# A change to a kernel

A Trainium2 kernel in Tile. Each change is traced through the code before it is run; then its result is given, and at the end why.

## The kernel

This version passes the check below.

~~~python
from collections import deque
from contextlib import ExitStack
from functools import partial
from itertools import count
import concourse.bass as bass
import concourse.tile as tile
from concourse import mybir
from concourse.masks import make_identity
from concourse._compat import with_exitstack
F32 = mybir.dt.float32
U16 = mybir.dt.uint16
AF = mybir.ActivationFunctionType
ALU = mybir.AluOpType
AX = mybir.AxisListType
PSUM = bass.MemoryType.PSUM
DRAM = bass.MemoryType.DRAM
@with_exitstack
def tile_conv_knn_mamba(ctx: ExitStack, tc: tile.TileContext, w: dict, out: bass.AP):
    nc = tc.nc
    x = w["x"]
    NB, C, H, W = x.shape
    L = H * W
    WS = 8
    NN = WS * WS
    K = 9
    KO = K - 1
    NQ = H // WS
    NW = W // WS
    NP = NW // 2
    Q = 512
    QH = Q // 2
    QJ = Q // 128
    O = w["L0_conv_ew"].shape[1]
    NS = w["L1_conv_A_log"].shape[2]
    R = w["L1_conv_dt_w"].shape[1]
    D = w["L1_conv_dt_w"].shape[2]
    NL = w["L1_conv_ln_g"].shape[0]
    NT = w["L1_conv_conv_w"].shape[1]
    HALO = NT - 1
    CB = 64
    NB3 = D // CB
    NPR = NS // 2
    EPS = 1e-5
    assert C == 96 and O == 2 * C and D == 2 * C and WS * W == Q and D == 128 + CB and NN == CB
    const = ctx.enter_context(tc.tile_pool(name="const", bufs=1))
    dram1 = ctx.enter_context(tc.tile_pool(name="dram1", bufs=1, space=DRAM))
    dram = ctx.enter_context(tc.tile_pool(name="dram", bufs=3, space=DRAM))
    ident = const.tile([128, 128], F32, name="ident")
    make_identity(nc, ident)
    cmat = const.tile([C, C], F32, name="cmat")
    nc.vector.tensor_scalar(cmat, ident[:C, :C], -1.0 / C, None, ALU.add)
    node = const.tile([NN, 1], F32, name="node")
    nc.gpsimd.iota(node, pattern=[[0, 1]], base=0, channel_multiplier=1, allow_small_or_imprecise_dtypes=True)
    minus_node = const.tile([NN, 1], F32, name="minus_node")
    nc.vector.tensor_scalar(minus_node, node, -1.0, None, ALU.mult)
    neg1 = const.tile([128, 1], F32, name="neg1")
    nc.vector.memset(neg1, -1.0)
    eps_t = const.tile([128, 1], F32, name="eps_t")
    nc.vector.memset(eps_t, EPS)
    NOH = 2
    ohs = []
    for i in range(NOH):
        oh = const.tile([128, 2, NN, KO], F32, name=f"oh{i}")
        for j in range(2):
            nc.vector.tensor_copy(
                oh[NN:128, j], ident[NN:128, NN:128].unsqueeze(2).to_broadcast([NN, NN, KO])
            )
        ohs.append(oh)
    NHS = 2
    own = const.tile([NN + 1, NN], F32, name="own")
    nc.vector.memset(own, -0.5)
    nc.vector.tensor_copy(own[:NN], ident[:NN, :NN])
    hss = []
    for i in range(NHS):
        hs = const.tile([NN + 1, NW, NN], F32, name=f"hs{i}")
        nc.vector.tensor_scalar(hs[:NN], ident[:NN, :NN].unsqueeze(1).to_broadcast([NN, NW, NN]), -1e30, None, ALU.mult)
        hss.append(hs)
    def load(name, shape, src):
        t = const.tile(shape, F32, name=name)
        nc.sync.dma_start(out=t, in_=src)
        return t
    def column(name, key, n=1):
        src = w[key].rearrange("(n p o) -> p n o", n=n, o=1)
        return load(name, [C, n, 1], src)
    def compact(name, src):
        t = const.tile([128, 2], F32, name=name)
        src = src.rearrange("(p o) -> p o", o=1)
        nc.scalar.dma_start(out=t[:, 0:1], in_=src[:128])
        for h in range(2):
            nc.scalar.dma_start(out=t[h * CB : (h + 1) * CB, 1:2], in_=src[128:])
        return t
    def rows(name, src, n):
        t = const.tile([128, 3, n], F32, name=name)
        nc.vector.memset(t, 0.0)
        nc.scalar.dma_start(out=t[:, 0, :], in_=src[:128])
        for h in range(2):
            nc.scalar.dma_start(out=t[h * CB : (h + 1) * CB, 1 + h, :], in_=src[128:])
        return t
    fc1T = load("fc1T", [C, C], w["L0_conv_fc1_w"])
    fc1_b, fc1_s, fc1_t = (column(f"fc1_{k}", f"L0_conv_fc1_{k}") for k in "bst")
    ewT = load("ewT", [C, 2, O], w["L0_conv_ew"].rearrange("(j p) o -> p j o", p=C))
    e_b, e_s, e_t = (compact(f"e{k}", w[f"L0_conv_e{k}"]) for k in "bst")
    fc2T = rows("fc2T", w["L0_conv_fc2_w"], C)
    fc2_b, fc2_s, fc2_t = (column(f"fc2_{k}", f"L0_conv_fc2_{k}") for k in "bst")
    with tc.tile_pool(name="scales", bufs=1) as sp:
        srow = sp.tile([128, C], F32, name="fc2_srow")
        nc.sync.dma_start(out=srow, in_=w["L0_conv_fc2_s"].unsqueeze(0).to_broadcast([128, C]))
        nc.vector.tensor_tensor(fc2T, fc2T, srow.unsqueeze(1).to_broadcast([128, 3, C]), ALU.mult)
    for bb, ss, tt in ((fc1_b, fc1_s, fc1_t), (e_b, e_s, e_t), (fc2_b, fc2_s, fc2_t)):
        nc.vector.tensor_tensor(bb, bb, ss, ALU.mult)
        nc.vector.tensor_tensor(bb, bb, tt, ALU.add)
    ewd = const.tile([C, O], F32, name="ewd")
    nc.vector.tensor_tensor(ewd, ewT[:, 0, :], ewT[:, 1, :], ALU.subtract)
    ew1 = ewT[:, 0, :]
    ew2 = ewT[:, 1, :]
    dup = ident.rearrange("p (h c) -> p h c", h=2)
    fold = const.tile([128, CB], F32, name="fold")
    nc.vector.tensor_tensor(fold, dup[:, 0], dup[:, 1], ALU.add)
    bsel = const.tile([128, NPR, 128], F32, name="bsel")
    nc.vector.tensor_copy(
        bsel.rearrange("k p (h c) -> k (p h) c", h=2),
        ident[:, R : R + NS].unsqueeze(2).to_broadcast([128, NS, CB]),
    )
    ones_cc = const.tile([C, C], F32, name="ones_cc")
    nc.vector.memset(ones_cc, 1.0)
    mhalf = const.tile([128, QJ], F32, name="mhalf")
    nc.vector.memset(mhalf, -0.5)
    NDA = 4
    das = [const.tile([128, NB3, Q], F32, name=f"da{i}") for i in range(NDA)]
    zeros = const.tile([128, NB3], F32, name="zeros")
    nc.vector.memset(zeros, 0.0)
    NHN = 2
    hns = []
    for i in range(NHN):
        t = const.tile([128, HALO + Q], F32, name=f"hn{i}")
        nc.vector.memset(t, 1.0)
        hns.append(t)
    dbls = []
    for i in range(2):
        t = const.tile([128, Q], F32, name=f"dbl{i}")
        nc.vector.memset(t, 1.0)
        dbls.append(t)
    conv_in, z_in, conv_b, xproj, dt_w, a_neg, dp_diag, out_w = ([] for _ in range(8))
    with tc.tile_pool(name="setup", bufs=2) as sp, tc.tile_pool(name="setup_ps", bufs=2, space=PSUM) as spp:
        for i in range(NL):
            iw = sp.tile([C, 2 * D], F32, tag="iw", name=f"in_w{i}")
            nc.scalar.dma_start(out=iw, in_=w["L1_conv_in_w"][i])
            g = sp.tile([C, 1], F32, tag="g", name=f"g{i}")
            nc.scalar.dma_start(out=g, in_=w["L1_conv_ln_g"][i].rearrange("(p o) -> p o", o=1))
            lb = sp.tile([C, C + 1], F32, tag="lb", name=f"lb{i}")
            nc.vector.memset(lb, 0.0)
            nc.scalar.dma_start(out=lb[:, C : C + 1], in_=w["L1_conv_ln_b"][i].rearrange("(p o) -> p o", o=1))
            gw = sp.tile([C, 2 * D], F32, tag="gw", name=f"gw{i}")
            nc.vector.tensor_scalar(gw, iw, g, None, ALU.mult)
            cm = sp.tile([C, C + 1], F32, tag="cm", name=f"cm{i}")
            nc.vector.memset(cm, 0.0)
            nc.vector.tensor_copy(cm[:, :C], cmat)
            pb = spp.tile([C + 1, 2 * D], F32, tag="pb", name=f"pb{i}")
            nc.tensor.matmul(pb, lhsT=cm, rhs=gw, start=True, stop=False)
            nc.tensor.matmul(pb, lhsT=lb, rhs=iw, start=False, stop=True)
            wz = const.tile([128, D], F32, name=f"z_in{i}")
            nc.vector.memset(wz, 0.0)
            nc.vector.tensor_copy(wz[: C + 1], pb[:, D:])
            z_in.append(wz)
            cw = sp.tile([C + 1, NT, D], F32, tag="cw", name=f"cw{i}")
            nc.scalar.dma_start(
                out=cw.rearrange("p k d -> p (k d)"),
                in_=w["L1_conv_conv_w"][i].rearrange("k d -> (k d)").unsqueeze(0).to_broadcast([C + 1, NT * D]),
            )
            wc = const.tile([128, NT, D], F32, name=f"conv_in{i}")
            nc.vector.memset(wc, 0.0)
            nc.vector.tensor_tensor(wc[: C + 1], cw, pb[:, :D].unsqueeze(1).to_broadcast([C + 1, NT, D]), ALU.mult)
            conv_in.append(wc)
            conv_b.append(compact(f"conv_b{i}", w["L1_conv_conv_b"][i]))
            xproj.append(rows(f"xproj{i}", w["L1_conv_xproj_w"][i], R + 2 * NS))
            out_w.append(rows(f"out_w{i}", w["L1_conv_out_w"][i], C))
            dw = const.tile([128, D], F32, name=f"dt_w{i}")
            nc.vector.memset(dw, 0.0)
            nc.scalar.dma_start(out=dw[:R], in_=w["L1_conv_dt_w"][i])
            nc.scalar.dma_start(out=dw[R + 2 * NS : R + 2 * NS + 1], in_=w["L1_conv_dt_b"][i].rearrange("(o d) -> o d", o=1))
            dt_w.append(dw)
            an = const.tile([128, NB3, NPR], F32, name=f"a{i}")
            for k in range(NB3):
                for h in range(2):
                    nc.scalar.dma_start(
                        out=an[h * CB : (h + 1) * CB, k, :],
                        in_=w["L1_conv_A_log"][i].rearrange("(k c) (n h) -> h k c n", c=CB, h=2)[h, k],
                    )
            nc.scalar.activation(an, an, AF.Exp)
            nc.vector.tensor_scalar(an, an, -1.0, None, ALU.mult)
            a_neg.append(an)
            dp = compact(f"dp{i}", w["L1_conv_Dp"][i])
            dd = const.tile([128, 2, 128], F32, name=f"dp_diag{i}")
            for j in range(2):
                nc.vector.tensor_scalar(dd[:, j, :], ident, dp[:, j : j + 1], None, ALU.mult)
            dp_diag.append(dd)
    gpT = load("gpT", [C, C], w["L1_conv_gp_w"])
    gp_b = column("gp_b", "L1_conv_gp_b")
    fusT = load("fusT", [C, 2, C], w["L1_conv_fus_w"].rearrange("(j p) o -> p j o", p=C))
    fus_b = column("fus_b", "L1_conv_fus_b")
    bn_g = column("bn_g", "L1_conv_bn_g")
    bn_b = column("bn_b", "L1_conv_bn_b")
    stats = const.tile([C, NB * NQ, nc.vector.BN_STATS_DIM], F32, name="stats")
    x1_d = [dram1.tile([C, L], F32, name=f"x1_d{b}") for b in range(NB)]
    o_d = [dram1.tile([C, L], F32, name=f"o_d{b}") for b in range(NB)]
    main = ExitStack()
    pr = main.enter_context(tc.tile_pool(name="ring", bufs=2))
    pb = main.enter_context(tc.tile_pool(name="ps_b", bufs=1, space=PSUM))
    pd = main.enter_context(tc.tile_pool(name="ps_d", bufs=1, space=PSUM))
    py = main.enter_context(tc.tile_pool(name="ps_y", bufs=1, space=PSUM))
    pm = main.enter_context(tc.tile_pool(name="ps_m", bufs=2, space=PSUM))
    seqs = {}
    between = deque()
    later = [[], []]
    late = []
    turn = count()
    unset = set(range(NDA))
    TABLE = object()
    means = {}
    gcs = {}
    NSEQ = 13
    def half(h):
        return slice(h * CB, (h + 1) * CB)
    closing, opening = [], []
    def apart(products, use):
        closing.append((products, use))
    def close_steps():
        while closing:
            products, use = closing.pop(0)
            opening.append(partial(use, products()))
    def open_steps():
        while opening:
            opening.pop(0)()
    nodes_of = {}
    chosen_of = {}
    def nearest(b, q):
        nm = f"{b}_{q}"
        xr = pr.tile([C, Q], F32, tag="seq", name=f"x_{nm}", bufs=NSEQ)
        seqs[b, q] = xr
        nc.sync.dma_start(out=xr, in_=x[b].rearrange("c h w -> c (h w)")[:, bass.ts(q, Q)])
        yield
        yield
        pf = pm.tile([C, Q], F32, tag="mm", name=f"pf_{nm}")
        nc.tensor.matmul(pf, lhsT=fc1T, rhs=xr, start=True, stop=True)
        y = pr.tile([C, Q], F32, tag="y0", name=f"y_{nm}")
        nodes_of[b, q] = y
        nc.scalar.activation(
            y.rearrange("p (w r c) -> p r w c", w=NW, r=WS),
            pf.rearrange("p (r w c) -> p r w c", r=WS, w=NW),
            AF.Identity,
            bias=fc1_b[:, 0, :],
            scale=fc1_s[:, 0, :],
        )
        yield
        sq = pr.tile([C, Q], F32, tag="sq", name=f"sq_{nm}")
        nc.gpsimd.tensor_tensor(sq, y, y, ALU.mult)
        yield
        ss = pm.tile([C, Q], F32, tag="mm", name=f"ss_{nm}")
        nc.tensor.matmul(ss, lhsT=ones_cc, rhs=sq, start=True, stop=True)
        nc.scalar.copy(sq[0:1], ss[0:1])
        ss_d = dram.tile([1, Q], F32, tag="ss_d", name=f"ssd_{nm}")
        nc.sync.dma_start(out=ss_d, in_=sq[0:1])
        r4 = pr.tile([128, 2, QJ], F32, tag="r4", name=f"r4_{nm}")
        nc.sync.dma_start(out=r4[:, 1], in_=ss_d.rearrange("o (p j) -> (o p) j", j=QJ))
        yield
        yield
        nc.gpsimd.tensor_scalar(r4[:, 0], r4[:, 1], 1e-24, None, ALU.max)
        nc.gpsimd.tensor_tensor(r4[:, 0], r4[:, 0], mhalf, ALU.pow)
        nc.gpsimd.tensor_tensor(r4[:, 1], r4[:, 1], r4[:, 0], ALU.mult)
        nc.gpsimd.tensor_tensor(r4[:, 1], r4[:, 1], r4[:, 0], ALU.mult)
        yield
        r4_d = dram.tile([2, Q], F32, tag="r4_d", name=f"r4d_{nm}")
        nc.sync.dma_start(out=r4_d.rearrange("t (p j) -> p t j", j=QJ), in_=r4[:, 0:2])
        rn = pr.tile([C, Q], F32, tag="rs", name=f"rn_{nm}")
        nc.sync.dma_start(out=rn, in_=r4_d[0:1, :].to_broadcast([C, Q]))
        hs = hss[(b * NQ + q) % NHS]
        nc.sync.dma_start(out=hs[NN : NN + 1].rearrange("o w j -> o (w j)"), in_=r4_d[1:2, :])
        yield
        yield
        xn = pr.tile([C, Q], F32, tag="xn", name=f"xn_{nm}", bufs=1)
        nc.gpsimd.tensor_tensor(xn, y, rn, ALU.mult)
        yield
        sc = pm.tile([128, NP, NN], F32, tag="mm", name=f"sc_{nm}")
        hs4 = hs.rearrange("k (p h) j -> k p h j", h=2)
        for h in range(2):
            nc.tensor.matmul(sc[half(h)], lhsT=own, rhs=hs4[:, :, h, :], start=True, stop=False)
            for p in range(NP):
                nodes = xn[:, bass.ts(2 * p + h, NN)]
                nc.tensor.matmul(sc[half(h), p, :], lhsT=nodes, rhs=nodes, start=False, stop=(p == NP - 1))
        scs = pr.tile([128, NP, NN], F32, tag="scs", name=f"scs_{nm}", bufs=1)
        nc.scalar.copy(scs, sc)
        yield
        idx = pr.tile([128, NP, KO], U16, tag="idx", name=f"idx_{nm}")
        for p in range(NP):
            m1 = pr.tile([128, KO], F32, tag="m1", name=f"m1_{nm}_{p}")
            nc.vector.max(m1, scs[:, p, :])
            nc.vector.max_index(idx[:, p, :], m1, scs[:, p, :])
            if p + 1 < NP:
                yield
        idx_d = dram.tile([NP, 128, KO], U16, tag="idx_d", name=f"idxd_{nm}")
        nc.sync.dma_start(out=idx_d.rearrange("p i k -> i p k"), in_=idx)
        chosen_of[b, q] = idx_d
    def edges(b, q):
        nm = f"{b}_{q}"
        y = nodes_of.pop((b, q))
        idx_d = chosen_of.pop((b, q))
        for hf in range(2):
            idb = pr.tile([NN, NP, NN * KO], U16, tag="idb", name=f"idb_{nm}_{hf}", bufs=1)
            nc.sync.dma_start(
                out=idb.rearrange("j w n -> j (w n)"),
                in_=idx_d.rearrange("(s p) i k -> s (p i k)", s=2)[hf : hf + 1].to_broadcast([NN, NP * NN * KO]),
            )
            yield
            for p in (1, 0):
                ohj = ohs[p][0:NN].rearrange("j w i k -> j w (i k)")
                numbers = idb[:, 2 * p : 2 * p + 2, :]
                if p == 0:
                    nc.gpsimd.tensor_scalar(ohj, numbers, node, None, ALU.is_equal)
                else:
                    nc.scalar.activation(ohj, numbers, AF.Abs, bias=minus_node)
                    nc.scalar.activation(ohj, ohj, AF.Relu, bias=1.0, scale=-1.0)
                yield
            vus = []
            for p in range(2):
                pv = pm.tile([128, 2, O], F32, tag="mm", name=f"pv_{nm}_{hf}_{p}")
                for h in range(2):
                    nodes = y[:, bass.ts(4 * hf + 2 * p + h, NN)]
                    nc.tensor.matmul(pv[0:NN, h, :], lhsT=nodes, rhs=ew2, start=True, stop=True)
                    nc.tensor.matmul(pv[NN:128, h, :], lhsT=nodes, rhs=ewd, start=True, stop=True)
                vu = pr.tile([128, 2, O], F32, tag="vu", name=f"vu_{nm}_{hf}_{p}")
                nc.scalar.copy(vu, pv)
                vus.append(vu)
                yield
            if hf == 0:
                hqa = pr.tile([128, Q], F32, tag="hqa", name=f"hqa_{nm}", bufs=1)
                hqb = pr.tile([128, QH], F32, tag="hqb", name=f"hqb_{nm}", bufs=1)
                hqa4 = hqa.rearrange("p (r w c) -> p w r c", r=WS, w=NW)
                hqb4 = hqb.rearrange("p (r w c) -> p w r c", r=WS, w=NP)
            for p in range(2):
                ohw = [ohs[p][:, h].rearrange("j i k -> j (i k)") for h in range(2)]
                at = next(turn) % NDA
                g3 = das[at]
                unset.add(at)
                for part in range(3):
                    t = pm.tile([128, Q], F32, tag="mm", name=f"t_{nm}_{hf}_{p}_{part}")
                    if part < 2:
                        nc.tensor.matmul(t, lhsT=vus[p][:, part, :128], rhs=ohw[part], start=True, stop=True)
                    else:
                        for h in range(2):
                            nc.tensor.matmul(
                                t[half(h)], lhsT=vus[p][:, h, 128:], rhs=ohw[h], start=True, stop=True
                            )
                    g = g3[:, part, :]
                    j = part // 2
                    nc.scalar.activation(g, t, AF.Gelu, bias=e_b[:, j : j + 1], scale=e_s[:, j : j + 1])
                    w2 = 2 * hf + p
                    later[1].append(
                        partial(
                            nc.vector.tensor_reduce,
                            hqb4[:, w2] if part == 2 else hqa4[:, 2 * w2 + part],
                            g.rearrange("p (r c k) -> p r c k", r=WS, k=KO),
                            AX.X,
                            ALU.max,
                        )
                    )
                if p == 0:
                    yield TABLE
            if hf == 1:
                t = pm.tile([128, Q], F32, tag="mm", name=f"ta_{nm}")
                nc.tensor.matmul(t, lhsT=ew1[:, :128], rhs=y, start=True, stop=True)
                sa = pr.tile([128, Q], F32, tag="sa", name=f"sa_{nm}", bufs=1)
                nc.scalar.activation(
                    sa.rearrange("p (r w c) -> p r w c", r=WS, w=NW),
                    t.rearrange("p (w r c) -> p r w c", r=WS, w=NW),
                    AF.Gelu,
                    bias=e_b[:, 0:1],
                    scale=e_s[:, 0:1],
                )
                t = pm.tile([128, QH], F32, tag="mm", name=f"tb_{nm}")
                y4 = y.rearrange("c (p h i) -> c h p i", h=2, i=NN)
                for h in range(2):
                    nc.tensor.matmul(t[half(h)], lhsT=ew1[:, 128:], rhs=y4[:, h], start=True, stop=True)
                sb = pr.tile([128, QH], F32, tag="sb", name=f"sb_{nm}", bufs=1)
                nc.scalar.activation(
                    sb.rearrange("p (r w c) -> p r w c", r=WS, w=NP),
                    t.rearrange("p (w r c) -> p r w c", r=WS, w=NP),
                    AF.Gelu,
                    bias=e_b[:, 1:2],
                    scale=e_s[:, 1:2],
                )
            nc.scalar.preload_act_table_set("natural_log_exp_and_others")
            yield
            yield
        yield
        late.append(partial(nc.vector.tensor_tensor, hqa, hqa, sa, ALU.max))
        late.append(partial(nc.vector.tensor_tensor, hqb, hqb, sb, ALU.max))
        yield
        xr = seqs[b, q]
        def product():
            pf = pm.tile([C, Q], F32, tag="mm", name=f"pf2_{nm}")
            nc.tensor.matmul(pf, lhsT=fc2T[:, 0, :], rhs=hqa, start=True, stop=False)
            pf4 = pf.rearrange("o (r p h c) -> o h r p c", r=WS, h=2, c=WS)
            for h in range(2):
                nc.tensor.matmul(
                    pf4[:, h],
                    lhsT=fc2T[:, 1 + h, :],
                    rhs=hqb.rearrange("k (r p c) -> k r p c", r=WS, c=WS),
                    start=False,
                    stop=(h == 1),
                )
            return pf
        apart(product, lambda pf: nc.vector.scalar_tensor_tensor(xr, pf, fc2_b[:, 0, :], xr, ALU.add, ALU.add))
        yield
        nc.sync.dma_start(out=x1_d[b][:, bass.ts(q, Q)], in_=xr)
        if q == 0:
            means[b] = pr.tile([C, NQ], F32, tag="mean", name=f"mean_{b}")
        nc.vector.reduce_sum(means[b][:, q : q + 1], xr, AX.X)
        yield
    def pooled(b):
        mean = pr.tile([C, 1], F32, tag="mean1", name=f"mean1_{b}")
        nc.vector.reduce_sum(mean, means.pop(b), AX.X)
        yield
        pg = pm.tile([C, 1], F32, tag="mm", name=f"pg_{b}")
        nc.tensor.matmul(pg, lhsT=gpT, rhs=mean, start=True, stop=True)
        yield
        gp = pr.tile([C, 1], F32, tag="gp", name=f"gp_{b}")
        nc.scalar.activation(gp, pg, AF.Relu, bias=gp_b[:, 0, :], scale=1.0 / L)
        yield
        gc = pr.tile([C, 1], F32, tag="gc", name=f"gc_{b}")
        def product():
            ps = pm.tile([C, 1], F32, tag="mm", name=f"pg2_{b}")
            nc.tensor.matmul(ps, lhsT=fusT[:, 1, :], rhs=gp, start=True, stop=True)
            return ps
        apart(product, lambda ps: nc.vector.tensor_tensor(gc, ps, fus_b[:, 0, :], ALU.add))
        yield
        gcs[b] = gc
    items = [(b, i, k) for b in range(NB) for i in range(NL) for k in range(NQ)]
    NI = len(items)
    made = {}
    carried = {}
    def norm(n):
        b, i, k = items[n]
        nm = f"{b}_{i}_{k}"
        seq = seqs[b, k]
        hn = hns[n % NHN]
        if k == 0:
            nc.gpsimd.memset(hn[:, :HALO], 0.0)
        else:
            nc.gpsimd.tensor_copy(hn[:, :HALO], hns[(n - 1) % NHN][:, Q:])
        pc = pm.tile([C, Q], F32, tag="mm", name=f"pc_{nm}")
        nc.tensor.matmul(pc, lhsT=cmat, rhs=seq, start=True, stop=True)
        sq = pr.tile([C, Q], F32, tag="sq", name=f"sqv_{nm}")
        nc.scalar.activation(sq, pc, AF.Square)
        yield
        ps = pm.tile([C, Q], F32, tag="mm", name=f"pvar_{nm}")
        nc.tensor.matmul(ps, lhsT=ones_cc, rhs=sq, start=True, stop=True)
        rs = pr.tile([C, Q], F32, tag="rs", name=f"rs_{nm}")
        nc.scalar.activation(rs, ps, AF.Ln, bias=eps_t[:C], scale=1.0 / C)
        nc.scalar.activation(rs, rs, AF.Exp, scale=-0.5)
        yield
        nc.gpsimd.tensor_tensor(hn[:C, HALO:], seq, rs, ALU.mult)
    def prelude(n):
        b, i, k = items[n]
        nm = f"{b}_{i}_{k}"
        hn = hns[n % NHN]
        xc = pr.tile([128, Q + QH], F32, tag="xc", name=f"xc_{nm}")
        z = pr.tile([128, Q + QH], F32, tag="z", name=f"z_{nm}", bufs=4)
        def project(wt, taps, part, out, bias):
            ps = pm.tile([128, QH if part else Q], F32, tag="mm", name=f"pj{part}_{nm}_{taps}")
            for t in range(taps):
                off = HALO + 1 - taps + t
                if part == 0:
                    nc.tensor.matmul(
                        ps, lhsT=wt[:, t, :128], rhs=hn[:, off : off + Q], start=(t == 0), stop=(t == taps - 1)
                    )
                    continue
                for h in range(2):
                    nc.tensor.matmul(
                        ps[half(h)],
                        lhsT=wt[:, t, 128:],
                        rhs=hn[:, off + h * QH : off + (h + 1) * QH],
                        start=(t == 0),
                        stop=(t == taps - 1),
                    )
            nc.scalar.activation(out[:, Q:] if part else out[:, :Q], ps, AF.Silu, bias=bias)
        project(conv_in[i], NT, 0, xc, conv_b[i][:, 0:1])
        yield TABLE
        project(conv_in[i], NT, 1, xc, conv_b[i][:, 1:2])
        for part in range(2):
            project(z_in[i].unsqueeze(1), 1, part, z, 0.0)
        nc.scalar.preload_act_table_set("natural_log_exp_and_others")
        yield
        dbl = dbls[n % 2]
        ps = pm.tile([R + 2 * NS, Q], F32, tag="mm", name=f"pd_{nm}")
        nc.tensor.matmul(ps, lhsT=xproj[i][:, 0, :], rhs=xc[:, :Q], start=True, stop=False)
        for h in range(2):
            nc.tensor.matmul(
                ps[:, bass.ts(h, QH)], lhsT=xproj[i][:, 1 + h, :], rhs=xc[:, Q:], start=False, stop=(h == 1)
            )
        nc.scalar.copy(dbl[: R + 2 * NS], ps)
        yield
        c_d = dram.tile([NS, Q], F32, tag="c_d", name=f"cd_{nm}")
        nc.sync.dma_start(out=c_d, in_=dbl[R + NS : R + 2 * NS, :])
        e = pr.tile([128, Q + QH], F32, tag="e", name=f"e_{nm}", bufs=1)
        rl = pr.tile([128, Q + QH], F32, tag="rl", name=f"rl_{nm}", bufs=1)
        va = pm.tile([128, Q], F32, tag="mm", name=f"pdta_{nm}")
        nc.tensor.matmul(va, lhsT=dt_w[i][:, :128], rhs=dbl, start=True, stop=True)
        vb = pm.tile([128, QH], F32, tag="mm", name=f"pdtb_{nm}")
        for h in range(2):
            nc.tensor.matmul(
                vb[half(h)], lhsT=dt_w[i][:, 128:], rhs=dbl[:, bass.ts(h, QH)], start=True, stop=True
            )
        for v, cols in ((va, slice(0, Q)), (vb, slice(Q, Q + QH))):
            nc.scalar.activation(e[:, cols], v, AF.Abs)
            nc.scalar.activation(rl[:, cols], v, AF.Relu)
        yield
        nc.scalar.activation(e, e, AF.Exp, scale=-1.0)
        s1 = pr.tile([128, Q + QH], F32, tag="s1", name=f"s1_{nm}", bufs=1)
        nc.scalar.activation(s1, e, AF.Identity, bias=1.0)
        ln = pr.tile([128, Q + QH], F32, tag="ln", name=f"ln_{nm}", bufs=1)
        nc.scalar.activation(ln, s1, AF.Ln)
        nc.scalar.activation(s1, s1, AF.Identity, bias=neg1)
        yield
        nc.gpsimd.tensor_tensor(e, e, s1, ALU.subtract)
        yield
        nc.gpsimd.tensor_tensor(ln, ln, e, ALU.add)
        yield
        nc.gpsimd.tensor_tensor(ln, ln, rl, ALU.add)
        yield
        delta = pr.tile([128, NB3, Q], F32, tag="delta", name=f"delta_{nm}")
        doubled(delta, ln)
        u = pr.tile([128, NB3, Q], F32, tag="u", name=f"u_{nm}")
        nc.gpsimd.tensor_tensor(s1, ln, xc, ALU.mult)
        made[n] = (xc, z, dbl, c_d, delta, u)
        yield
        doubled(u, s1)
    def doubled(t, src):
        for h in range(2):
            for k in range(2):
                nc.sync.dma_start(out=t[half(h), k, :], in_=src[half(k), :Q])
            for k in range(2):
                nc.sync.dma_start(out=t[half(h), 2, bass.ts(k, QH)], in_=src[half(k), Q:])
    def chosen(n, p):
        b, i, k = items[n]
        nm = f"{b}_{i}_{k}_{p}"
        _, _, _, c_d, delta, _ = made[n]
        ct = pr.tile([128, Q], F32, tag="ct", name=f"ct_{nm}", bufs=4)
        for h in range(2):
            nc.sync.dma_start(out=ct[half(h)], in_=c_d[2 * p + h : 2 * p + h + 1, :].to_broadcast([CB, Q]))
        at = next(turn) % NDA
        da = das[at]
        if at in unset:
            nc.scalar.copy(da[:, :, 0], zeros)
            unset.remove(at)
        for c in range(NB3):
            nc.scalar.activation(da[:, c, 1:Q], delta[:, c, 1:], AF.Exp, scale=a_neg[i][:, c, p : p + 1])
        return ct, da
    def carry(n):
        _, i, _ = items[n]
        first = pr.tile([128, NB3, NPR], F32, tag="first", name=f"first_{n}")
        carried[n] = first
        d0 = made[n][4][:, :, 0:1].to_broadcast([128, NB3, NPR])
        nc.gpsimd.tensor_tensor(first, a_neg[i], d0, ALU.mult)
        yield
        nc.scalar.activation(first, first, AF.Exp)
        yield
        for part in range(2):
            cols = bass.ts(part, NPR // 2)
            nc.gpsimd.tensor_tensor(first[:, :, cols], first[:, :, cols], state[:, :, cols], ALU.mult)
            yield
            yield
    def bcast(n, p):
        bt = pb.tile([128, Q], F32, tag="bt", name=f"bt_{n}_{p}")
        nc.tensor.matmul(bt, lhsT=bsel[:, p, :], rhs=made[n][2], start=True, stop=True)
        return bt
    def times_b(n, p, bt):
        db = pd.tile([128, NB3, Q], F32, tag="db", name=f"db_{n}_{p}")
        nc.vector.tensor_tensor(db, made[n][5], bt.unsqueeze(1).to_broadcast([128, NB3, Q]), ALU.mult)
        return db
    def folded(n, p, hb, y):
        i = items[n][1]
        xc = made[n][0]
        if p == 0:
            nc.tensor.matmul(y[0], lhsT=dp_diag[i][:, 0, :], rhs=xc[:, :Q], start=True, stop=False)
            nc.tensor.matmul(y[1], lhsT=dp_diag[i][:, 1, :], rhs=xc[:, Q:], start=True, stop=False)
        for h in range(2):
            nc.tensor.matmul(y[0][half(h)], lhsT=fold, rhs=hb[:, h, :], start=False, stop=(p == NPR - 1))
        for h in range(2):
            nc.tensor.matmul(
                y[1][half(h)], lhsT=fold, rhs=hb[:, 2, bass.ts(h, QH)], start=False, stop=(p == NPR - 1)
            )
    def gate(n, y):
        z = made[n][1]
        nc.vector.tensor_tensor(z[:, :Q], z[:, :Q], y[0], ALU.mult)
        nc.vector.tensor_tensor(z[:, Q:], z[:, Q:], y[1], ALU.mult)
    def tail(n):
        b, i, k = items[n]
        nm = f"{b}_{i}_{k}"
        seq = seqs[b, k]
        z = made[n][1]
        def product():
            po = pm.tile([C, Q], F32, tag="mm", name=f"pow_{nm}")
            nc.tensor.matmul(po, lhsT=out_w[i][:, 0, :], rhs=z[:, :Q], start=True, stop=False)
            for h in range(2):
                nc.tensor.matmul(
                    po[:, bass.ts(h, QH)], lhsT=out_w[i][:, 1 + h, :], rhs=z[:, Q:], start=False, stop=(h == 1)
                )
            return po
        apart(product, lambda po: nc.vector.tensor_tensor(seq, seq, po, ALU.add))
        del made[n]
        if i == NL - 1:
            yield
            yield
            po = pm.tile([C, Q], F32, tag="mm", name=f"po_{nm}")
            nc.tensor.matmul(po, lhsT=fusT[:, 0, :], rhs=seq, start=True, stop=True)
            o = pr.tile([C, Q], F32, tag="xn", name=f"o_{nm}", bufs=1)
            nc.scalar.activation(o, po, AF.Identity, bias=gcs[b])
            yield
            yield
            nc.vector.bn_stats(stats[:, b * NQ + k, :], o)
            nc.sync.dma_start(out=o_d[b][:, bass.ts(k, Q)], in_=o)
    def drain(*several):
        several = list(several)
        while several:
            open_steps()
            several = [g for g in several if next(g, several) is not several]
            close_steps()
            for rest in (*later, late):
                while rest:
                    rest.pop(0)()
        open_steps()
    main.enter_context(tc.manual_schedule())
    drain(nearest(0, 0))
    for q in range(NQ):
        drain(*([nearest(0, q + 1)] if q + 1 < NQ else []), *([edges(0, q)] if q < NQ - 2 else []))
    for n in range(2):
        drain(norm(n))
        drain(prelude(n))
    AHEAD = 2
    order = [(n, p) for n in range(NI) for p in range(NPR)]
    coming = deque(order)
    soon = {}
    def ahead():
        if coming:
            t = coming.popleft()
            soon[t] = chosen(*t)
    def step_on(several):
        kept = False
        for steps in list(several):
            step = next(steps, several)
            kept = kept or step is TABLE
            if step is several:
                several.remove(steps)
        return kept
    for _ in range(AHEAD):
        ahead()
    bt = bcast(*order[0])
    db = times_b(*order[0], bt)
    going, preps = [edges(0, NQ - 2)], []
    held = False
    state = y = behind = None
    near_row = NQ
    edge_row = NQ - 1
    for _ in range(3):
        next(going[0])
    for m, (n, p) in enumerate(order):
        b, i, k = items[n]
        nm = f"{b}_{i}_{k}"
        after = order[m + 1] if m + 1 < len(order) else None
        if n % 2 == 1 and p == 5 and near_row < NB * NQ:
            going.append(nearest(*divmod(near_row, NQ)))
            near_row += 1
        if n % 2 == 1 and p == 5 and edge_row < NB * NQ:
            going.append(edges(*divmod(edge_row, NQ)))
            edge_row += 1
        between.extend(later[0])
        later = [later[1], []]
        if p == 0 and k == 0:
            state = pr.tile([128, NB3, NPR], F32, tag="state", name=f"state_{nm}")
        if p == 0 and i == 0 and k == 5:
            going.append(pooled(b))
        if p == 0 and n + 2 < NI:
            going.insert(0, norm(n + 2))
        if p == 4 and n + 2 < NI:
            preps.append(prelude(n + 2))
        if p == 5 and k + 1 < NQ:
            going.append(carry(n + 1))
        ct, da = soon.pop((n, p))
        if after is not None:
            bt = bcast(*after)
        if p == 1 and n:
            gate(n - 1, y)
        if p == 6 and n:
            going.append(tail(n - 1))
        open_steps()
        if p == 2:
            ahead()
        held = step_on(going)
        if p != 4:
            held |= step_on(preps)
            close_steps()
        if between and p not in (0, 1):
            between.popleft()()
        if k:
            nc.vector.tensor_tensor(db[:, :, 0], db[:, :, 0], carried[n][:, :, p], ALU.add)
        if between and p not in (0, 1):
            between.popleft()()
        while late:
            late.pop(0)()
        hb = pr.tile([128, NB3, Q], F32, tag="hb", name=f"hb_{nm}_{p}", bufs=3)
        nc.vector.tensor_tensor_scan(*(t.rearrange("p c q -> p (c q)") for t in (hb, da, db)), 0.0, ALU.mult, ALU.add)
        if after is not None:
            db = times_b(*after, bt)
        if p == 4:
            ahead()
            held |= step_on(preps)
            close_steps()
        if behind is not None:
            if p == 1:
                y = [
                    py.tile([128, Q], F32, tag="ya", name=f"ya_{nm}"),
                    py.tile([128, QH], F32, tag="yb", name=f"yb_{nm}"),
                ]
            folded(*behind, y)
        if k + 1 < NQ:
            nc.gpsimd.tensor_copy(state[:, :, p : p + 1], hb[:, :, Q - 1 : Q])
        nc.gpsimd.tensor_tensor(hb, hb, ct.unsqueeze(1).to_broadcast([128, NB3, Q]), ALU.mult)
        behind = (n, p, hb)
        while not held and len(soon) < AHEAD and coming:
            ahead()
    folded(*behind, y)
    gate(NI - 1, y)
    drain(*going, tail(NI - 1))
    main.close()
    mv = const.tile([C, nc.vector.BN_AGGR_DIM], F32, name="mv")
    nc.vector.bn_aggr(mv, stats.rearrange("p n s -> p (n s)"))
    gain = const.tile([C, 1], F32, name="gain")
    nc.scalar.activation(gain, mv[:, 1:2], AF.Sqrt, bias=eps_t[:C])
    nc.vector.reciprocal(gain, gain)
    nc.vector.tensor_tensor(gain, gain, bn_g[:, 0, :], ALU.mult)
    shift = const.tile([C, 1], F32, name="shift")
    nc.vector.tensor_tensor(shift, mv[:, 0:1], gain, ALU.mult)
    nc.vector.tensor_tensor(shift, bn_b[:, 0, :], shift, ALU.subtract)
    F = L // 2
    with tc.tile_pool(name="bn", bufs=3) as pn:
        for b in range(NB):
            for h in range(2):
                cols = bass.ts(h, F)
                o = pn.tile([C, F], F32, tag="o", name=f"bo_{b}_{h}")
                nc.sync.dma_start(out=o, in_=o_d[b][:, cols])
                r = pn.tile([C, F], F32, tag="r", name=f"br_{b}_{h}")
                nc.sync.dma_start(out=r, in_=x1_d[b][:, cols])
                nc.scalar.activation(o, o, AF.Identity, bias=shift, scale=gain)
                nc.vector.tensor_tensor(o, o, r, ALU.add)
                nc.scalar.dma_start(out=out[b].rearrange("c h w -> c (h w)")[:, cols], in_=o)
_SWAPPED = ("L1_conv_conv_w",)
_TRANSPOSED = ("L0_conv_fc1_w", "L0_conv_ew", "L0_conv_fc2_w", "L1_conv_gp_w", "L1_conv_fus_w")
def kernel(**inputs):
    import numpy as np
    import concourse.bacc as bacc
    from concourse.bass_utils import run_bass_kernel_spmd
    nc = bacc.Bacc("TRN2", target_bir_lowering=False, num_devices=1)
    arrays, aps = {}, {}
    for name, a in inputs.items():
        a = np.asarray(a)
        a = np.swapaxes(a, 1, 2) if name in _SWAPPED else a.T if name in _TRANSPOSED else a
        a = np.ascontiguousarray(a)
        arrays[f"in_{name}"] = a
        aps[name] = nc.dram_tensor(f"in_{name}", a.shape, mybir.dt.from_np(a.dtype), kind="ExternalInput").ap()
    out = nc.dram_tensor("out", arrays["in_x"].shape, F32, kind="ExternalOutput").ap()
    with tile.TileContext(nc) as tc:
        tile_conv_knn_mamba(tc, aps, out)
    r = run_bass_kernel_spmd(nc, [arrays], core_ids=[0])
    return r.results[0]["out"]
~~~

## The check

Each version is built for the chip and then run in the instruction-level simulator with its race detector on. The run must end, and the outputs must be finite and agree with the reference within bounds. A version can fail by a data race, a semaphore race, a deadlock, NaN or inf, wrong values, a read of memory that it has not written, or a refusal by the build. The simulator fills memory that was never written with NaN and refuses most reads of bytes that still belong to an earlier tile. Tile gives a tile its slot at its first write; tiles of one tag take their slots in the order in which the code first writes them, while other ready work may be reordered; a deadlock over slots is found when the kernel is built.

## Change 1, to the kernel above

~~~diff
--- before.py
+++ after.py
@@ -688,33 +688,32 @@
         ct, da = soon.pop((n, p))
         if after is not None:
             bt = bcast(*after)
+        if k:
+            nc.vector.tensor_tensor(db[:, :, 0], db[:, :, 0], carried[n][:, :, p], ALU.add)
         if p == 1 and n:
             gate(n - 1, y)
+        elif opening:
+            open_steps()
+        elif between and p not in (0, 1):
+            between.popleft()()
+        open_steps()
+        hb = pr.tile([128, NB3, Q], F32, tag="hb", name=f"hb_{nm}_{p}", bufs=3)
+        nc.vector.tensor_tensor_scan(*(t.rearrange("p c q -> p (c q)") for t in (hb, da, db)), 0.0, ALU.mult, ALU.add)
         if p == 6 and n:
             going.append(tail(n - 1))
-        open_steps()
         if p == 2:
             ahead()
         held = step_on(going)
-        if p != 4:
-            held |= step_on(preps)
-            close_steps()
-        if between and p not in (0, 1):
-            between.popleft()()
-        if k:
-            nc.vector.tensor_tensor(db[:, :, 0], db[:, :, 0], carried[n][:, :, p], ALU.add)
+        if p == 4:
+            ahead()
+        held |= step_on(preps)
+        close_steps()
         if between and p not in (0, 1):
             between.popleft()()
         while late:
             late.pop(0)()
-        hb = pr.tile([128, NB3, Q], F32, tag="hb", name=f"hb_{nm}_{p}", bufs=3)
-        nc.vector.tensor_tensor_scan(*(t.rearrange("p c q -> p (c q)") for t in (hb, da, db)), 0.0, ALU.mult, ALU.add)
         if after is not None:
             db = times_b(*after, bt)
-        if p == 4:
-            ahead()
-            held |= step_on(preps)
-            close_steps()
         if behind is not None:
             if p == 1:
                 y = [
~~~

### Trace

1. The hunk, in order.
   - The `carried` add into `db[:, :, 0]` (PSUM tag `db`) moves up to just after `bcast`.
   - A chain is new: gate at p==1, `elif opening: open_steps()`, `elif between` pop one, then `open_steps()`.
   - `hb` and the scan move above `step_on(going)`.
   - For every p, `step_on(preps)` and `close_steps()` follow the going steps; at p==4 `ahead()` comes before them.
   - One `between` pop remains, then `late`, `times_b`. Tiles touched include `das`, `carried`, `db`, `hb`, tag `mm`.

2. Is `carried[n]` ready? The `p == 6` test and the split `bass.ts(part, NPR // 2)` fit NPR=8, used below. `carry(n+1)` starts at p=5: multiply at 5, Exp at 6, columns 0-3 at p=7, an empty step at p=0, columns 4-7 at p=1 of n+1. The moved add first needs column 0 at p=0 and column 4 at p=4. Both are issued earlier. State column 0 is overwritten at the end of p=0, after the p=7 read. Closed.

3. Is `made[n+1]` set before `carry` and `chosen`? `prelude(n+1)` starts at p=4 of n-1 and sets `made` on its ninth step, p=4 of n. `carry` reads at p=5, `chosen(n+1, 0)` at p=6. Closed.

4. `hb` has three slots; the scan writes a slot whose readers were issued with `folded` a trip or more earlier. `times_b` still follows the scan that reads the single `db` slot. `ahead()` at p=4 still follows the scan reading `da`. Closed by those line orders.

5. Can the p==1 branch leave `opening` unserved? The `open_steps()` after the chain runs always, so each `mm` product gets its use one trip later, as before. Closed.

6. What does the chain do to the `between` rate? Before: two pops on each trip with p≥2. Now: two only if `opening` is empty on entry; otherwise one. The queued calls are `tensor_reduce` reads of `das`, a manual ring of 4 (`next(turn) % NDA`). Nothing but program order ties a reduce to the old contents: issued after the next writer, it reads the new contents. So the counts matter.

7. Edges by hand. The generator starts at p=5 of odd n. Its sixth step (TABLE) falls at p=2 of n+1, its seventh at p=3; the fourteenth and fifteenth fall at p=2 and 3 of n+2. Ring in such an item:
   - p=2: `ahead()` takes a for (n,4); edges take a+1.
   - p=3: edges take a+2; the end loop takes a+3 for (n,5).
   - p=4: `ahead()` takes a+4, that is a, for (n,6).
   - p=5 end: (n,7) takes slot a+1.
   - p=6 end: (n+1,0) takes slot a+2.
   
   Through `later`, the three reduces of a+1 reach `between` at p=4, those of a+2 at p=5. Three are due by the end of p=5, six by the end of p=6. The old rate gives 2+2+2=6, exactly enough.

8. Is `opening` ever nonempty at p=4, 5 or 6? Edges call `apart` on step 19, p=7, opened at p=0. `tail` calls it at p=6, opened at p=7. `pooled(b)` is appended at p=0 with i=0, k=5; its steps are p=0 mean, p=1 `pg`, p=2 `gp`, p=3 `apart(product, ...)`. `close_steps()` at p=3 fills `opening`, so at p=4 the chain takes `elif opening` and skips a pop.

9. Does that item also hold edges? For b=0 it is n=5. `edge_row` starts at NQ-1: row NQ-1 begins at n=1, row NQ, edges(1,0), at n=3, with its second half at n=5, p=2 and 3. This needs NB≥2; the shape is not printed.
   Pops at n=5: p=4 one, p=5 two, p=6 two, five in all. The sixth is the part 2 reduce of a+2. At the end of p=6 nothing is held (TABLE comes only at p=2 and p=4) and `soon` has one entry, so `chosen(6, 0)` writes Exp into all three parts of that slot. The sixth reduce issues at p=7 and reads decay factors instead of Gelu values.

10. Consequence: `hqb4[:, 3]` of edges(1,0), two windows of 64 channels, holds maxima of Exp values. `late` and fc2 carry them into x1, the sequence and the batch statistics. The accesses are ordered by Tile and finite, so there is no race and no NaN.

11. Weighing: the moved scan and `carried` add hold. The skipped pop at n=5, p=4 breaks a drain with no slack, on every schedule if NB≥2. The forecast is finite wrong values; the remaining doubt is a single batch or a loose bound.

Verdict before the run: it gives wrong values (chance of passing: 10 in 100).

### Result

The version read memory that it had not written, or went out of bounds.

~~~text
RuntimeError: Attempt to read data for sbuf tensor hqb_1_0_2987 (id: 415) accessed memory that's potentially conflicting with
  - hqb_0_7_2315 (line 336, id: 339)
~~~

## Trying a fix

Steps 8 and 9 found the skipped pop. At n=5, p=6, `late` reads `hqb_1_0_2987` (id 415) before the sixth reduce writes `hqb4[:, 3]`; in this one-slot tag those bytes still belong to `hqb_0_7_2315` (line 336, id 339). Dropping `elif opening` restores the pop.

~~~diff
--- before.py
+++ after.py
@@ -693,6 +693,4 @@
         if p == 1 and n:
             gate(n - 1, y)
-        elif opening:
-            open_steps()
         elif between and p not in (0, 1):
             between.popleft()()
~~~

Every trip with p of 2 or more again takes up to two calls, so p=4, 5 and 6 issue all six reduces before `late` and before the end loop reuses a+2. The unconditional `open_steps()` still serves each product. The scan and the `carried` add stay where the change put them. The remaining risk is a hidden order fault in the moved `ahead()` and `step_on(preps)`; their counts and ring order recount as before, so a pass is likely. Chance of passing: 90 in 100.

The patched version passed the check.

The run confirms that the restored pop removes the message; the patched version was not run on a chip. The patch cures the fault, since the sixth reduce is again issued before `late` and before its `das` slot is reused. It gives up the chain's choice of `opening` in place of a pop. `late` still rests on a count; emptying `between` just before `while late` would also mend it.

## Why change 1 failed

The check's rule decides: most reads of bytes that still belong to an earlier tile are refused, the `late` maximum's among them. Before the change, two pops per trip with p≥2, whatever `opening` held, met both the `late` read and the `das` reuse.

A chip would be harmed too, though not run: by the code's order the max takes stale values, and call 19's fc2 matmuls read them at p=7 before the late reduce, since `tail(4)`'s use makes the chain skip a pop there too.

The trace in hindsight. Steps 7 to 9 found the skipped pop and counted five pops correctly. Step 10 went wrong: "`late` and fc2 carry them into x1" assumes that the sixth reduce, issued at p=7, precedes the `late` maximum. That reduce also follows the fc2 product, which `close_steps()` issues at p=7 ahead of the remaining pop, so its Exp maxima never reach x1. Step 11's forecast of finite wrong values falls with it: that the accesses are ordered does not keep the `late` maximum from reading bytes of `hqb` that the new tile has not yet written.

Step 7 had listed the deadline as the `das` reuse only. No step placed `late.append(partial(nc.vector.tensor_tensor, hqb, hqb, sb, ALU.max))` on a trip. Counting the yields gives call 18, p=6, and `while late` follows in that same trip, before the `chosen(6, 0)` at its end.

Step 9's overwritten `das` slot is a true second fault of the failing version, later in program order, which the run did not reach. The patched version does not have it, since its second pop at p=6 issues the sixth reduce before `chosen(6, 0)`. Step 9's condition NB≥2 is settled by the tile of batch 1 in the message.

To carry over. When a change alters how many deferred calls are issued per trip, count them against every consumer in program order, the reader of their output as well as the reuse of their input buffer, and take the earliest deadline as the first failure.
